# A change to a kernel

A Trainium2 kernel in raw Bass. Each change is traced through the code before it is run; then its result is given, and at the end why.

## The inputs

The reference program's inputs, by name, type and shape:

~~~text
L0_attn_x: float32 [8, 512, 256]
L0_attn_W_qkv: float32 [256, 768]
L0_attn_b_qkv: float32 [768]
L0_attn_W_proj: float32 [256, 256]
L0_attn_b_proj: float32 [256]
L0_ffn_gate_w: float32 [7, 256]
L0_ffn_expert_bias: float32 [7]
L0_ffn_sw1: float32 [256, 256]
L0_ffn_sb1: float32 [256]
L0_ffn_sw2: float32 [256, 256]
L0_ffn_sb2: float32 [256]
L0_ffn_rw1: float32 [7, 256, 256]
L0_ffn_rb1: float32 [7, 256]
L0_ffn_rw2: float32 [7, 256, 256]
L0_ffn_rb2: float32 [7, 256]
~~~

## The kernel

This version passes the check below. Parts that the changes do not touch are left out, as marked.

~~~python
# ... lines 1 to 3 stand in the diff
from concourse import mybir
F32 = mybir.dt.float32
F32R = mybir.dt.float32r
U32 = mybir.dt.uint32
I32 = mybir.dt.int32
ALU = mybir.AluOpType
ACT = mybir.ActivationFunctionType
AX = mybir.AxisListType
P = 128
B, T, C = 8, 512, 256
HEADS = 16
DH = C // HEADS
TT = T // P
NT = B * TT
CH = C // P
HH = HEADS // CH
DIST = [0] + [1 << k for k in range(T.bit_length() - 1)]
ND = len(DIST)
E = 7
SHARED = E
EPS = 1e-5
SCALE = DH ** -0.5
ROW = C + 2
BLIND = 2
TILES_B = 12
RT = (B - BLIND) * TILES_B
SLOTS = RT * P
# ... lines 31 to 44 stand in the diff
def constants():
    c = np.zeros((P, NCONST), np.float32)
    p = np.arange(P)
    def put(name, v):
# ... lines 49 to 55 stand in the diff
    put("ones", np.ones((1, P)))
    put("edges", np.arange(NT)[None] * P)
    put("tile_no", np.arange(RT)[None])
    put("lane", p[:, None])
    put("rank0", (E - 1 - np.arange(E))[None])
    put("expert", np.arange(E)[None])
    put("token2", 2 * (np.arange(NT)[None] * P + p[:, None]))
    put("row_expert", np.where(p < 2 * E, p % E, -1)[:, None])
# ... lines 64 to 70 stand in the diff
            s[d, :, ch // DH, d, ch] = 1.0
    return c, s.reshape(P, 8 * P)
def batch_plan(routed):
    steps = []
    for i in range(TILES_B + 3 if routed else 0):
        steps += [("down", i - 3)] if 0 <= i - 3 < TILES_B else []
# ... lines 77 to 99 stand in the diff
    for _ in range(2 if _s[0] == "turn" else 1 if _s[0] in ("qkv", "shared_up", "shared_down", "pv", "project") else 0):
        USE.setdefault(_s, []).append(sum(map(len, USE.values())))
USES = sum(map(len, USE.values()))
BANKS = 3
assert USES % BANKS == 0
BANK_USES = USES // BANKS
def build(nc, x, w_qkv, b_qkv, w_proj, bias_rows, gate_t, expert_bias, w1, w2, sb1, consts, spread,
# ... lines 107 to 112 left out
    with ExitStack() as ctx:
        def sb(name, shape, dt=F32):
            return ctx.enter_context(nc.sbuf_tensor(name, shape, dt))
        def bank(name):
            return ctx.enter_context(nc.psum_tensor(name, [P, 512], F32))
        def sem(name):
            return ctx.enter_context(nc.semaphore(name))
        rows = sb("rows", [P, NT, ROW])
        xnt = sb("xnt", [P, B, CH * T])
# ... lines 122 to 125 left out
        sp_r = sb("sp_r", [P, 8, P], F32R)
# ... lines 127 to 129 left out
        gate = sb("gate", [P, CH, E])
# ... lines 131 to 134 left out
        qkv = sb("qkv", [P, 6, T])
        prod = sb("prod", [P, RING, T])
        part = sb("part", [P, 2, T])
        acc = sb("acc", [P, CH, T])
# ... lines 139 to 147 left out
        ys = sb("ys", [P, 2, C])
        pick = sb("pick", [16, 4, P], F32R)
        home = sb("home", [P, 4], U32)
        homef = sb("homef", [P, 2])
        lg = part[:].rearrange("p a b -> p (a b)")[:, 0:NT * E].rearrange("p (t e) -> p t e", e=E)
        weight = sb("weight", [P, 2, NT])
        where = sb("where", [P, 2, NT], U32)
        where_pad = sb("where_pad", [P, E + TAIL], U32)
# ... lines 156 to 182 stand in the diff
        logit_done, lg_done = sem("logit_done"), sem("lg_done")
        brow_done, brow_in = sem("brow_done"), sem("brow_in")
        rank_done, count_done, gap_done, exp_done = map(sem, ("rank_done", "count_done", "gap_done", "exp_done"))
        route_done, pad_done = sem("route_done"), sem("pad_done")
        scattered = sem("scattered")
        d_full = [sem(f"d_full{i}") for i in range(BANKS)]
# ... lines 189 to 195 stand in the diff
        hs_h, hs_l = sem("hs_h"), sem("hs_l")
        sh_stored = sem("sh_stored")
        xs_in = [sem("xs_in0"), sem("xs_in1")]
        tx_done, xs_hi, xs_lo = sem("tx_done"), sem("xs_hi"), sem("xs_lo")
        up_done, gelu_done = sem("up_done"), sem("gelu_done")
        th_done, hr_hi, hr_lo = sem("th_done"), sem("hr_hi"), sem("hr_lo")
        down_done, y_made = sem("down_done"), sem("y_made")
        y_out = [sem("y_out0"), sem("y_out1")]
        home_f, home_done, pick_done = sem("home_f"), sem("home_done"), sem("pick_done")
        dve_done = sem("dve_done")
        act_turn, pool_turn, dve_turn, sp_turn = map(sem, ("act_turn", "pool_turn", "dve_turn", "sp_turn"))
        c_in = [sem("c_in0"), sem("c_in1")]
        g_parts, silu_done, sg_done, o_made = sem("g_parts"), sem("silu_done"), sem("sg_done"), sem("o_made")
        c_out = [sem("c_out0"), sem("c_out1")]
        def chunk_list():
# ... lines 211 to 225 stand in the diff
        def hold(eng, turn, s, v):
            eng.wait_ge(s, v)
            if turn is not None and not isinstance(v, int):
                eng.sem_inc(turn, 1)
        def drained(eng, turn, b, use):
            hold(eng, turn, d_free[use % BANKS], b * BANK_USES + use // BANKS + 2)
        def use_of(kind, i, j=0):
# ... lines 233 to 240 left out
        def _(sp):
            for b in range(2):
                sp.dma_start(rows[:, b * TT:(b + 1) * TT, 0:C], x_b[b]).then_inc(x_in[b], 16)
            sp.dma_start(cst[:], consts).then_inc(small_in, 16)
            sp.dma_start(bqkv[:], b_qkv).then_inc(small_in, 16)
            sp.dma_start(bs1[:], sb1).then_inc(small_in, 16)
            sp.dma_start(gate[:], gate_t.rearrange("(c p) e -> p c e", p=P)).then_inc(small_in, 16)
            sp.dma_start(ebias[:], expert_bias.rearrange("(a e) -> a e", a=1).to_broadcast([P, E])).then_inc(small_in, 16)
            sp.dma_start(sco[0:16].rearrange("p a b c -> p (a b c)")[:, 0:256], bias_rows[:, 0:C]).then_inc(brow_in, 16)
            sp.dma_start(prb[0:16].rearrange("p a b c -> p (a b c)")[:, 0:256], bias_rows[:, C:2 * C]).then_inc(brow_in, 16)
# ... lines 251 to 258 stand in the diff
                    drained(sp, sp_turn, b, use_of("shared_down", i))
                sp.dma_start(shared_b[bass.ds(b, 1)].rearrange("a p t c -> p (a t) c"), sh_out).then_inc(sh_stored, 16)
            sp.wait_ge(scattered, 16 * (2 * NT + E + TAIL - 4))
            for n in range(2):
                sp.wait_ge(y_out[n], 32)
            with sp.Fori(BLIND, B) as b:
                for kind, i in batch_plan(True):
# ... lines 266 to 271 left out
                    if kind == "shared_down" and i == 1:
                        for j in range(2):
                            drained(sp, sp_turn, b, use_of("shared_down", j))
                        sp.dma_start(shared_b[bass.ds(b, 1)].rearrange("a p t c -> p (a t) c"), sh_out)\
                            .then_inc(sh_stored, 16)
            sp.wait_ge(sh_stored, 16 * (B + 1))
            for n in range(2):
                sp.wait_ge(y_out[n], 16 * (RT // 2 + 2))
            with sp.Fori(0, B // 2) as g:
                for n in range(2):
                    hold(sp, sp_turn, c_out[n], g * 16 + 16)
                    cx, csh, cy = comb(n)
                    b = g * 2 + n
                    sp.dma_start(cx, x_b[bass.ds(b, 1)].rearrange("a p t c -> p (a t) c")).then_inc(c_in[n], 16)
                    sp.dma_start(csh, shared_b[bass.ds(b, 1)].rearrange("a p t c -> p (a t) c")).then_inc(c_in[n], 16)
                    sp.dma_start(cy, routed_b[bass.ds(b, 1)].rearrange("a p t c -> p (a t) c")).then_inc(c_in[n], 16)
            for n in range(2):
                sp.wait_ge(c_out[n], 16 * (B // 2 + 1))
# ... lines 290 to 337 stand in the diff
                                           ALU.subtract).then_inc(p_l, 1)
                    if kind == "pv" and i % ND:
                        h, d = i // ND, i % ND
                        n = h * (ND - 1) + d - 1
                        lo = DIST[d]
                        if d == 1:
                            drained(pool, None, b, use_of("pv", i - 1))
                        pool.wait_ge(part_added, b * 18 + n + 2)
                        drained(pool, None, b, use_of("pv", i))
                        pool.tensor_tensor(acc[:, h, lo:T], acc[:, h, lo:T], part[:, n % 2, lo:T],
                                           ALU.add).then_inc(part_added, 1)
                    if kind == "tx":
                        m = m0 + i
                        pool.wait_ge(down_done, m + 1)
                        pool.sem_inc(pool_turn, 1)
                        pool.tensor_copy(pick[:, i % 4, :], tile_row[:, bass.ds(m, 1)].to_broadcast([16, P]))\
                            .then_inc(pick_done, 1)
                    if kind == "down":
                        m = m0 + i
                        pool.wait_ge(home_done, m + 3)
                        pool.wait_ge(y_made, m + 2)
                        pool.sem_inc(pool_turn, 1)
                        pool.indirect_dma_start(
# ... lines 361 to 370 stand in the diff
                    cx, csh, cy = comb(n)
                    pool.wait_ge(silu_done, b + 1)
                    pool.tensor_tensor(cy[:, :, 0:C], csh, xnt[:, bass.ds(b, 1), :].rearrange("p a (t c) -> p (a t) c", c=C),
                                       ALU.mult).then_inc(sg_done, 1)
        @block.scalar
        def _(act):
# ... lines 377 to 383 stand in the diff
                src, hi, lo = chunks[n]
                act.wait_ge(raw_in[n % RING], 16 * (n // RING + 1))
# ... lines 386 to 398 stand in the diff
            act.activation(weight[:, 1, :], rk[7][:, 0:NT], ACT.Exp).then_inc(exp_done, 1)
            def batch(b, routed):
                def full(use):
                    wait(d_full[use % BANKS], b * BANK_USES + use // BANKS + 1)
                    return bank_d[use % BANKS], d_free[use % BANKS]
                m0 = (b - BLIND) * TILES_B
                for kind, i in batch_plan(routed):
                    if kind == "split":
                        act.activation(t_h[:].rearrange("p c n -> p (c n)"),
                                       xnt[:, bass.ds(b, 1), :].rearrange("p a n -> p (a n)"), ACT.Copy).then_inc(split_h, 1)
                    if kind == "qkv":
                        half, which = divmod(i, 3)
                        src, free = full(USE[kind, i][0])
                        act.activation(qkv[:, i, :], src[:], ACT.Identity,
                                       bias=bqkv[:, which * CH + half:which * CH + half + 1]).then_inc(free, 1)
                    if kind == "shared_up":
                        src, free = full(USE[kind, i][0])
                        wait(sh_stored, b * 16 + 16)
                        act.activation(hs[:, i, :], src[:], ACT.Gelu, bias=bs1[:, i:i + 1]).then_inc(free, 1)
                        if i == 1:
                            for j in range(2):
                                drained(act, act_turn, b, use_of(kind, j))
                            act.activation(t_h[:], hs[:], ACT.Copy).then_inc(hs_h, 1)
                    if kind == "shared_down":
                        src, free = full(USE[kind, i][0])
# ... lines 424 to 429 stand in the diff
                    if kind == "turn":
                        wait(normed, b * 2 + i + 1)
                        act.activation(phl[:, :, :, 0, :], prb[:], ACT.Copy).then_inc(p_h, 1)
                        for j, use in enumerate(USE[kind, i]):
                            src, free = full(use)
                            act.activation(turned[:, i, j, :], src[:], ACT.Copy).then_inc(free, 1)
                    if kind == "mix_split":
                        wait(part_added, b * 18 + 20)
                        act.activation(t_h[:], acc[:], ACT.Copy).then_inc(mix_h, 1)
                    if kind == "project":
                        src, free = full(USE[kind, i][0])
                        act.activation(xnt[:, bass.ds(b, 1), i * T:(i + 1) * T].rearrange("p a n -> p (a n)"),
                                       src[:], ACT.Copy).then_inc(free, 1)
                    m = m0 + i
                    if kind == "tx":
                        wait(tx_done, m + 3)
                        wait(up_done, m + 1)
                        act.activation(xs_h[:].rearrange("p c n -> p (c n)"), bank_tx[:, 0:C], ACT.Copy).then_inc(xs_hi, 1)
                    if kind == "up":
                        wait(up_done, m + 2)
                        wait(th_done, m + 1)
                        act.activation(hr[:], bank_up[:, 0:C], ACT.Gelu).then_inc(gelu_done, 1)
# ... lines 452 to 455 left out
                    if kind == "down":
                        wait(down_done, m + 5)
                        wait(y_out[i % 2], 16 * ((b - BLIND) * (TILES_B // 2) + i // 2 + 2))
                        act.activation(ys[:, i % 2, :], bank_down[:, 0:C], ACT.Copy).then_inc(y_made, 1)
# ... lines 460 to 463 left out
            act.sem_inc(c_out[0], 16)
            act.sem_inc(c_out[1], 16)
            with act.Fori(0, B // 2) as g:
                for n in range(2):
                    b = g * 2 + n
                    cx, csh, cy = comb(n)
                    wait(g_parts, b * 8 + 8)
                    act.activation(csh, cy[:, :, C:2 * C], ACT.Silu).then_inc(silu_done, 1)
                    wait(o_made, b + 1)
                    act.dma_start(out_b[bass.ds(b, 1)].rearrange("a p t c -> p (a t) c"), cx).then_inc(c_out[n], 16)
        @block.vector
        def _(dve):
            count = [0]
            def step(ins, base=None):
                count[0] += 1
# ... lines 479 to 485 stand in the diff
                r = raw[0:16].rearrange("p a b c -> p (a b c)")[:, 0:C]
                dst = brow[:, j * C:(j + 1) * C]
                tmp = part[0:16, 0, j * C:(j + 1) * C]
                step(dve.tensor_copy(dst, r))
                step(dve.tensor_tensor(tmp, r, dst.bitcast(F32), ALU.subtract))
                step(dve.tensor_scalar(tmp, tmp, k("row_lo")[0:16], None, ALU.mult))
                step(dve.scalar_tensor_tensor(dst, dst.bitcast(F32), k("row_hi")[0:16], tmp, ALU.mult, ALU.add))
            step(dve.tensor_scalar(part[0:16, 1, 0:P], k("ones")[0:16], k("row_expert")[0:16], None, ALU.mult))
            step(dve.tensor_scalar(dense_pick[:], part[0:16, 1, 0:P], -1.0, None, ALU.is_equal))
# ... lines 495 to 523 stand in the diff
                return a.rearrange("p (a e) -> p a e", a=1).to_broadcast([P, NT, E])
            rank, win, sel1, sel2, slot, tmp, total = map(te, rk[0:7])
            small = rk[7]
            step(dve.tensor_copy(rank, row_e(k("rank0"))))
            for s in range(1, E):
                step(dve.tensor_tensor(win[:, :, 0:E - s], lg[:, :, 0:E - s], lg[:, :, s:E], ALU.is_ge))
# ... lines 530 to 533 left out
            dve.tensor_tensor(win, sel1, sel2, ALU.add).then_inc(rank_done, 1)
# ... lines 535 to 538 left out
            dve.tensor_tensor(small[:, 0:NT], weight[:, 1, :], weight[:, 0, :], ALU.subtract).then_inc(gap_done, 1)
# ... lines 540 to 545 left out
                step(dve.tensor_tensor_scan(tmp[:, :, e], k("ones")[:, 0:NT], total[:, :, e], 0.0, ALU.mult, ALU.add))
# ... lines 547 to 559 left out
            step(dve.tensor_tensor_scan(end, k("ones")[:, 0:E], tiles, 0.0, ALU.mult, ALU.add))
# ... lines 561 to 577 left out
            step(dve.tensor_tensor(over, pad[:, 0:E], end, ALU.is_ge))
            step(dve.scalar_tensor_tensor(pad[:, 0:E], over, FAR, pad[:, 0:E], ALU.mult, ALU.add))
            step(dve.tensor_scalar(pad[:, E:], k("tail"), end[:, E - 1:E], None, ALU.add))
            step(dve.tensor_copy(where_pad[:], pad))
            dve.wait_ge(exp_done, 1)
            step(dve.tensor_scalar(small[:, 0:NT], weight[:, 1, :], 1.0, None, ALU.add))
# ... lines 584 to 590 stand in the diff
                origin = b * per + start if not isinstance(b, int) else None
                def mark(ins):
                    step(ins, origin)
                def full(use):
                    dve.wait_ge(d_full[use % BANKS], b * BANK_USES + use // BANKS + 1)
                    return bank_d[use % BANKS], d_free[use % BANKS]
                m0 = (b - BLIND) * TILES_B
                for kind, i in batch_plan(routed):
# ... lines 599 to 605 left out
                    if kind in ("product", "product_rest"):
                        for j in range(2):
                            drained(dve, None, b, use_of("qkv", 3 * i + j))
                        for d in range(ND)[:RING] if kind == "product" else range(ND)[RING:]:
                            lo = DIST[d]
                            n = i * ND + d
                            dve.wait_ge(prod_used, b * 2 * ND + n + 1)
# ... lines 613 to 619 stand in the diff
                        dve.wait_ge(s_free, b * 2 + i + 2)
                        mark(dve.tensor_reduce(red[:, 0], sco[:].rearrange("p t d h -> p t h d"), AX.X, ALU.max))
                        dve.tensor_tensor(sco[:], sco[:],
                                          red[:, 0:1].rearrange("p a t h -> p t a h").to_broadcast([P, TT, ND, HH]),
                                          ALU.subtract).then_inc(shifted, 1)
                    if kind == "soft_norm":
# ... lines 626 to 628 left out
                        dve.tensor_tensor(prb[:], prb[:],
                                          red[:, 2:3].rearrange("p a t h -> p t a h").to_broadcast([P, TT, ND, HH]),
                                          ALU.mult).then_inc(normed, 1)
                    if kind == "shared_up" and i == 1:
                        dve.wait_ge(hs_h, b + 1)
                        dve.tensor_tensor(t_l[:], hs[:], t_h[:].bitcast(F32), ALU.subtract).then_inc(hs_l, 1)
                    if kind == "pv":
                        h, d = i // ND, i % ND
                        lo = DIST[d]
                        src, free = full(USE[kind, i][0])
                        if d == 0:
                            dve.wait_ge(sh_stored, b * 16 + 32)
                            dve.wait_ge(mix_l, b + 1)
                            drained(dve, None, b, use_of("qkv", 3 * h + 2))
                            dve.tensor_tensor(acc[:, h, :], src[:], qkv[:, 3 * h + 2, :], ALU.mult).then_inc(free, 1)
                        else:
                            n = h * (ND - 1) + d - 1
                            dve.wait_ge(part_added, b * 18 + n + 1)
                            at = lo % 2
# ... lines 648 to 674 left out
            dve.sem_inc(mix_l, 1)
# ... lines 676 to 680 left out
            with dve.Fori(0, B // 2) as g:
                for n in range(2):
# ... lines 683 to 685 left out
                    for j in range(2):
                        for t in range(TT):
# ... lines 688 to 690 left out
                            ins = dve.scalar_tensor_tensor(half, half, w, other, ALU.mult, ALU.add)
                            ins.then_inc(g_parts, 1)
                        dve.wait_ge(g_parts, b * 8 + j * 4 + 4)
                    dve.wait_ge(sg_done, b + 1)
                    dve.tensor_tensor(cx, cx, cy[:, :, 0:C], ALU.add).then_inc(o_made, 1)
        @block.tensor
# ... lines 697 to 729 stand in the diff
                    for a, w in ((0, 0), (0, 1), (1, 0)):
                        mm = pe.matmul(dst, left[a](c), right[w](c), start=first and n == 0,
                                       stop=last and n == 3 * CH - 1)
                        n += 1
                return mm
            def batch(b, routed):
# ... lines 736 to 741 left out
                for kind, i in batch_plan(routed):
# ... lines 743 to 756 left out
                    if kind in ("shared_down", "project"):
# ... lines 758 to 765 left out
                        for j in range(2):
                            s = slice((2 * i + j) * P, (2 * i + j + 1) * P)
                            o = dst[:, j * C:(j + 1) * C]
                            three(o, [lambda c: t_h[:, c, s], lambda c: t_l[:, c, s]], [wh, wl], last=False)
                            mm = pe.matmul(o, dense_pick[:], bias, start=False, stop=True)
                        mm.then_inc(fullsem, 1)
                    if kind == "scores":
                        pe.wait_ge(s_free, b * 2 + i + 1)
# ... lines 774 to 784 stand in the diff
                        for j, use in enumerate(USE[kind, i]):
                            dst, fullsem = take(use)
                            n0 = (0, SECOND * 2 * HH)[j]
                            for t in range(TT):
                                mm = pe.transpose(dst[:, t * P:(t + 1) * P], flat[:, t, n0:n0 + P], ident)
                            mm.then_inc(fullsem, 1)
                    if kind == "pv":
                        h, d = i // ND, i % ND
                        if d == 0:
                            for j in range(2):
                                drained(pe, None, b, use_of("turn", h, j))
                        dst, fullsem = take(USE[kind, i][0])
                        lo = DIST[d] // 2 * 2
# ... lines 798 to 800 left out
                    if kind == "tx":
                        pe.wait_ge(xs_in[i % 2], 16 * ((b - BLIND) * (TILES_B // 2) + i // 2 + 1))
                        pe.wait_ge(xs_lo, m + 1)
                        for c in range(CH):
                            mm = pe.transpose(bank_tx[:, c * P:(c + 1) * P], xs[:, i % 2, c * P:(c + 1) * P], ident)
                        mm.then_inc(tx_done, 1)
                    if kind == "th":
                        pe.wait_ge(gelu_done, m + 2)
                        pe.wait_ge(hr_lo, m + 1)
                        for c in range(CH):
                            mm = pe.transpose(bank_th[:, c * P:(c + 1) * P], hr[:, c * P:(c + 1) * P], ident)
# ... lines 812 to 834 left out
def kernel(L0_attn_x, L0_attn_W_qkv, L0_attn_b_qkv, L0_attn_W_proj, L0_attn_b_proj, L0_ffn_gate_w,
# ... lines 836 to 841 left out
    a["b_qkv"] = np.asarray(L0_attn_b_qkv).reshape(-1, P).T
    a["sb1"] = np.asarray(L0_ffn_sb1).reshape(-1, P).T
    a["gate_t"] = np.asarray(L0_ffn_gate_w).T
    a["w1"] = np.concatenate([np.asarray(L0_ffn_rw1), np.asarray(L0_ffn_sw1)[None]])
    a["w2"] = np.concatenate([np.asarray(L0_ffn_rw2), np.asarray(L0_ffn_sw2)[None]])
    routed = np.concatenate([np.asarray(L0_ffn_rb1), np.asarray(L0_ffn_rb2)], axis=1)
# ... lines 848 to 854 stand in the diff
        args[name] = nc.dram_tensor(f"in_{name}", v.shape, F32, kind="ExternalInput").ap()
    args["out"] = nc.dram_tensor("out_x", (B, T, C), F32, kind="ExternalOutput").ap()
    args["slots_dram"] = nc.dram_tensor("slots", (SLOTS, ROW), F32, kind="Internal").ap()
    args["routed_dram"] = nc.dram_tensor("routed", (2 * B * T, C), F32, kind="Internal").ap()
    args["shared_dram"] = nc.dram_tensor("shared", (B * T, C), F32, kind="Internal").ap()
    build(nc, **args)
    r = run_bass_kernel_spmd(nc, [arrays], core_ids=[0])
    return r.results[0]["out_x"]
~~~

## The check

Each version is built for the chip and then run in the instruction-level simulator with its race detector on. The run must end, and the outputs must be finite and agree with the reference within bounds. A version can fail by a data race, a semaphore race, a deadlock, NaN or inf, wrong values, a read of memory that it has not written, or a refusal by the build. The simulator fills memory that was never written with NaN and refuses most reads of bytes that still belong to an earlier tile.

## Change 1, to the kernel above

~~~diff
--- before.py
+++ after.py
@@ -1,3 +1,4 @@
+import itertools
 from contextlib import ExitStack
 import numpy as np
 import concourse.bass as bass
@@ -31,14 +32,15 @@
 TAIL = SLOTS // P - 2 * NT
 FAR = 1.0e6
 SECOND = ND - 8
+SENDS_FIRST = 22
 RING = 4
 assert RT >= 2 * NT + E - 1 and 128 * 8 == P * 8
 CONST = {}
 _at = 0
-for _name, _n in (("ident", P), ("head_sum", HH), ("mask", TT * ND), ("before", P), ("ones", P),
+for _name, _n in (("ident", P), ("head_sum", 2 * (ND - 1) * HH + HH), ("mask", TT * ND), ("before", P), ("ones", P),
                   ("edges", NT), ("tile_no", RT), ("lane", 1), ("rank0", E), ("expert", E),
                   ("token2", NT), ("row_expert", 1), ("row_hi", 1), ("row_lo", 1), ("tail", TAIL),
-                  ("minus_half", TT)):
+                  ("minus_half", NT)):
     CONST[_name] = (_at, _n)
     _at += _n
 NCONST = _at
@@ -49,7 +51,7 @@
         at, n = CONST[name]
         c[:, at:at + n] = np.broadcast_to(np.asarray(v, np.float32), (P, n))
     put("ident", np.eye(P))
-    put("head_sum", (p[:, None] // DH == np.arange(HH)[None, :]))
+    put("head_sum", (p[:, None] // DH == np.arange(2 * (ND - 1) * HH + HH)[None, :] - (ND - 1) * HH))
     tok = np.arange(TT)[None, :, None] * P + p[:, None, None]
     put("mask", np.where(tok >= np.array(DIST)[None, None, :], 0.0, -1e30).reshape(P, -1))
     put("before", p[:, None] < p[None, :])
@@ -64,7 +66,7 @@
     put("row_hi", ((p < E) | (p == 2 * E))[:, None])
     put("row_lo", (((p >= E) & (p < 2 * E)) | (p == 2 * E + 1))[:, None])
     put("tail", np.arange(TAIL)[None] * P + p[:, None])
-    put("minus_half", np.full((1, TT), -0.5))
+    put("minus_half", np.full((1, NT), -0.5))
     s = np.zeros((8, 2, HH, 8, P), np.float32)
     for d in range(8):
         for ch in range(P):
@@ -77,23 +79,21 @@
         steps += [("th", i - 2)] if 0 <= i - 2 < TILES_B else []
         steps += [("up", i - 1)] if 0 <= i - 1 < TILES_B else []
         steps += [("tx", i)] if i < TILES_B else []
-    plan = [("split", 0)] + [("qkv", i) for i in range(3)] + [("product", 0), ("product_rest", 0)]
+    def fill(n):
+        taken = steps[:n]
+        del steps[:n]
+        return taken
+    plan = [("split", 0)] + fill(3)
+    plan += [("qkv", i) for i in range(2)] + [("product", 0)] + [("qkv", 2), ("product_rest", 0)]
     plan += [("qkv", i) for i in range(3, 6)]
-    plan += [("shared_up", 0), ("shared_up", 1)]
-    plan += [("scores", 0), ("product", 1), ("soft_max", 0)]
-    plan += steps[:9]
-    plan += [("shared_down", 0), ("shared_down", 1)]
-    plan += [("product_rest", 1), ("scores", 1), ("soft_norm", 0), ("turn", 0), ("soft_max", 1)]
-    steps = steps[9:]
-    rest = max(0, len(steps) - 2 * ND)
-    for h in range(CH):
-        for i in range(ND):
-            plan += [("pv", h * ND + i)]
-            if h == 0 and i == 0:
-                plan += [("soft_norm", 1), ("turn", 1)]
-            plan += steps[:1]
-            steps = steps[1:]
-    plan += [("mix_split", 0)] + steps + [("project", 0), ("project", 1)]
+    plan += [("scores", 0), ("score_turn", 0), ("shared_up", 0), ("product", 1), ("soft_max", 0), ("shared_up", 1)]
+    plan += fill(4)
+    plan += [("product_rest", 1), ("scores", 1), ("score_turn", 1), ("soft_norm", 0)]
+    plan += [("shared_down", 0), ("shared_down", 1), ("turn", 0), ("soft_max", 1)]
+    plan += fill(3) + [("soft_norm", 1), ("turn", 1)]
+    for n in range(CH * ND):
+        plan += [("pv", n)] + fill(2 if n % 2 else 1)
+    plan += [("mix_split", 0)] + fill(len(steps)) + [("project", 0), ("project", 1)]
     return plan
 USE = {}
 for _s in [s for s in batch_plan(False)]:
@@ -156,27 +156,32 @@
         tile_ef = sb("tile_ef", [P, RT])
         tile_ei = sb("tile_ei", [1, RT], I32)
         tile_row = sb("tile_row", [16, RT])
-        stats = sb("stats", [P, TT, 6])
-        mv = sb("mv", [P, TT, 2])
-        rstd = sb("rstd", [P, 2, TT])
+        ysf = ys[:].rearrange("p a b -> p (a b)")
+        mv = ysf[:, 0:2 * NT].rearrange("p (t a) -> p t a", a=2)
+        rstd = ysf[:, 2 * NT:4 * NT].rearrange("p (a t) -> p a t", a=2)
+        stats = ysf[:, 4 * NT:4 * NT + 6 * TT].rearrange("p (t a) -> p t a", a=6)
         def k(name):
             at, n = CONST[name]
             return cst[:, at:at + n]
         ident = k("ident")
         qf = qkv[:].rearrange("p a b -> p (a b)")
         rk = [qf[:, 1024 + i * 256:1024 + (i + 1) * 256] for i in range(8)]
-        xt_f = qkv[:, 0:CH, :]
-        xr = acc[:].rearrange("p c (t n) -> p (c t) n", n=C)
-        sh_out = xr
+        xt_f = [qkv[:, 0:CH, :], qkv[:, CH:2 * CH, :]]
+        sh_rows = acc[:].rearrange("p c (t n) -> p (c t) n", n=C)
+        xr = [sh_rows, qkv[:, 4:6, :].rearrange("p c (t n) -> p (c t) n", n=C)]
+        score_t = part
+        sh_out = sh_rows
         hs = acc
         zpad = xs[:, 0, :]
         bank_d = [bank(f"bank_d{i}") for i in range(BANKS)]
         bank_s, bank_tx, bank_up, bank_th, bank_down = map(
             bank, ("bank_s", "bank_tx", "bank_up", "bank_th", "bank_down"))
+        xt_bank = [bank_d[0:2], [bank_d[2], bank_th]]
+        logit_bank = [bank_s, bank_up]
         x_in = [sem(f"x_in{i}") for i in range(B)]
         small_in = sem("small_in")
         raw_in = [sem(f"raw_in{i}") for i in range(RING)]
-        hi_made, lo_made = sem("hi_made"), sem("lo_made")
+        hi_made, lo_early, lo_late = sem("hi_made"), sem("lo_early"), sem("lo_late")
         mv_done, rstd_done, pool_ve = sem("mv_done"), sem("rstd_done"), sem("pool_ve")
         xr_done, rows_done = sem("xr_done"), sem("rows_done")
         t_done, xt_done = sem("t_done"), sem("xt_done")
@@ -189,7 +194,7 @@
         d_free = [sem(f"d_free{i}") for i in range(BANKS)]
         split_h, split_l = sem("split_h"), sem("split_l")
         prod_ready, prod_used = sem("prod_ready"), sem("prod_used")
-        s_free = sem("s_free")
+        s_free, sums_out, s_full = map(sem, ("s_free", "sums_out", "s_full"))
         shifted, exped, normed, p_h, p_l = map(sem, ("shifted", "exped", "normed", "p_h", "p_l"))
         part_added = sem("part_added")
         mix_h, mix_l = sem("mix_h"), sem("mix_l")
@@ -211,15 +216,15 @@
             wq = w_qkv.rearrange("(c p) n -> p c n", p=P)
             for h in range(3):
                 yield (wq[:, :, h * C:(h + 1) * C], wqkv_h[:, :, h * C:(h + 1) * C], wqkv_l[:, :, h * C:(h + 1) * C])
-            for h in range(2):
-                yield (spread[:, h * 512:(h + 1) * 512], sp_r[:, 4 * h:4 * h + 4, :], None)
             yield (w_proj.rearrange("(c p) n -> p c n", p=P), wp_h[:], wp_l[:])
             for e in [SHARED] + list(range(E)):
                 yield (w1[e].rearrange("(c p) n -> p c n", p=P), w1_h[:, e], w1_l[:, e])
                 yield (w2[e].rearrange("(c p) n -> p c n", p=P), w2_h[:, e], w2_l[:, e])
         chunks = list(chunk_list())
+        chunks += [(spread[:, h * 512:(h + 1) * 512], sp_r[:, 4 * h:4 * h + 4, :], None) for h in range(2)]
         NCH = len(chunks)
-        EARLY = 8
+        EARLY = 6
+        LOWS = NCH - 2
         def staged(n, like):
             a = prod[:, n % RING, :]
             return a.rearrange("p (c n) -> p c n", c=like.shape[1]) if len(like.shape) == 3 else a
@@ -251,8 +256,12 @@
             for b in range(2, B):
                 sp.dma_start(rows[:, b * TT:(b + 1) * TT, 0:C], x_b[b]).then_inc(x_in[b], 16)
             for n, (src, hi, lo) in enumerate(chunks):
-                if n >= RING:
-                    sp.wait_ge(lo_made, n - RING + 1)
+                m = n - RING
+                if m >= 0:
+                    if m < EARLY:
+                        sp.wait_ge(lo_early, m + 1)
+                    else:
+                        sp.wait_ge(lo_late, m - EARLY + 1)
                 sp.dma_start(staged(n, src), src).then_inc(raw_in[n % RING], 16)
             with sp.Fori(0, BLIND) as b:
                 for i in range(2):
@@ -290,48 +299,41 @@
         @block.gpsimd
         def _(pool):
             pool.sem_inc(part_added, 2)
-            pool.sem_inc(rows_done, 1)
+            pool.sem_inc(rows_done, 2)
             pool.wait_ge(small_in, 80)
-            def low(n):
+            pool.wait_ge(mv_done, NT)
+            pool.tensor_scalar(rstd[:, 0, :], mv[:, :, 1], EPS, None, ALU.add).then_inc(pool_ve, 1)
+            pool.wait_ge(pool_ve, 1)
+            pool.tensor_tensor(rstd[:, 1, :], rstd[:, 0, :], k("minus_half"), ALU.pow).then_inc(rstd_done, 1)
+            with pool.Fori(0, B // 2) as g:
+                for n in range(2):
+                    b = g * 2 + n
+                    hold(pool, pool_turn, xr_done, b * TT + TT)
+                    pool.tensor_copy(rows[:, bass.ds(b * TT, TT), 0:C], xr[n]).then_inc(rows_done, 1)
+            for n in range(EARLY, LOWS):
                 src, hi, lo = chunks[n]
                 pool.wait_ge(hi_made, n + 1)
-                if lo is None:
-                    pool.wait_ge(lo_made, n)
-                    pool.sem_inc(lo_made, 1)
-                else:
-                    pool.tensor_tensor(lo, staged(n, hi), hi.bitcast(F32), ALU.subtract).then_inc(lo_made, 1)
-            for n in range(EARLY):
-                low(n)
-            with pool.Fori(0, B) as b:
-                pool.wait_ge(mv_done, b * TT + TT)
-                pool.sem_inc(pool_turn, 1)
-                pool.tensor_scalar(rstd[:, 0, :], mv[:, :, 1], EPS, None, ALU.add).then_inc(pool_ve, 1)
-                pool.wait_ge(pool_ve, b + 1)
-                pool.tensor_tensor(rstd[:, 1, :], rstd[:, 0, :], k("minus_half"), ALU.pow).then_inc(rstd_done, 1)
-                pool.wait_ge(xr_done, b * TT + TT)
-                pool.sem_inc(pool_turn, 1)
-                pool.tensor_copy(rows[:, bass.ds(b * TT, TT), 0:C], xr).then_inc(rows_done, 1)
-            for n in range(EARLY, NCH):
-                low(n)
-            pool.wait_ge(rows_done, B + 1)
+                pool.tensor_tensor(lo, staged(n, hi), hi.bitcast(F32), ALU.subtract).then_inc(lo_late, 1)
             pool.memset(zpad[:], 0.0).then_inc(pad_done, 1)
             pool.wait_ge(pad_done, 1)
             pool.memset(zpad[:, C:C + 1], FAR).then_inc(pad_done, 1)
             pool.wait_ge(route_done, 1)
-            for t in range(NT):
-                for j in range(2):
-                    pool.indirect_dma_start(
-                        slots_dram, bass.IndirectOffsetOnAxis(ap=where[:, j, t:t + 1], axis=0),
-                        rows[:, t, :], None, bounds_check=SLOTS - 1, oob_is_err=False).then_inc(scattered, 16)
+            pool.wait_ge(rows_done, B + 2)
             pool.wait_ge(pad_done, 2)
-            for n in range(E + TAIL):
-                pool.indirect_dma_start(
-                    slots_dram, bass.IndirectOffsetOnAxis(ap=where_pad[:, n:n + 1], axis=0),
-                    zpad, None, bounds_check=SLOTS - 1, oob_is_err=False)\
-                    .then_inc(y_out[n % 2] if n < 4 else scattered, 16)
-            def batch(b, routed):
+            def send(n):
+                if n < 2 * NT:
+                    at, src, signal = where[:, n % 2, n // 2:n // 2 + 1], rows[:, n // 2, :], scattered
+                else:
+                    n -= 2 * NT
+                    at, src, signal = where_pad[:, n:n + 1], zpad, y_out[n % 2] if n < 4 else scattered
+                pool.indirect_dma_start(slots_dram, bass.IndirectOffsetOnAxis(ap=at, axis=0), src, None,
+                                        bounds_check=SLOTS - 1, oob_is_err=False).then_inc(signal, 16)
+            def batch(b, routed, sends):
                 m0 = (b - BLIND) * TILES_B
                 for kind, i in batch_plan(routed):
+                    if kind == "pv":
+                        for n in itertools.islice(sends, 1):
+                            send(n)
                     if kind == "turn":
                         pool.wait_ge(p_h, b * 2 + i + 1)
                         pool.tensor_tensor(phl[:, :, :, 1, :], prb[:], phl[:, :, :, 0, :].bitcast(F32),
@@ -361,10 +363,15 @@
                             routed_dram, bass.IndirectOffsetOnAxis(ap=home[:, i % 4:i % 4 + 1], axis=0),
                             ys[:, i % 2, :], None, bounds_check=2 * NT * P - 1, oob_is_err=False)\
                             .then_inc(y_out[i % 2], 16)
-            with pool.Fori(0, BLIND) as b:
-                batch(b, False)
+            sends = iter(range(2 * NT + E + TAIL))
+            for b in range(BLIND):
+                for n in itertools.islice(sends, SENDS_FIRST):
+                    send(n)
+                batch(b, False, sends)
+            for n in sends:
+                send(n)
             with pool.Fori(BLIND, B) as b:
-                batch(b, True)
+                batch(b, True, iter(()))
             with pool.Fori(0, B // 2) as g:
                 for n in range(2):
                     b = g * 2 + n
@@ -377,7 +384,7 @@
             def wait(s, v):
                 hold(act, act_turn, s, v)
             act.sem_inc(sh_stored, 16)
-            act.sem_inc(xt_done, 1)
+            act.sem_inc(xt_done, 2 * CH * 2)
             act.sem_inc(gelu_done, 1)
             act.sem_inc(y_made, 1)
             def high(n):
@@ -386,13 +393,16 @@
                 act.activation(hi, staged(n, hi), ACT.Copy).then_inc(hi_made, 1)
             for n in range(EARLY):
                 high(n)
-            with act.Fori(0, B) as b:
-                for c in range(CH):
-                    wait(t_done, b * CH + c + 1)
+            with act.Fori(0, B // 2) as g:
+                for n in range(2):
+                    b = g * 2 + n
+                    wait(t_done, b * CH + 3 * CH)
                     wait(logit_done, b + 1)
-                    act.activation(xt_f[:, c, :], bank_d[c][:], ACT.Copy).then_inc(xt_done, 1)
-                    act.activation(xnt[:, bass.ds(b, 1), c * T:(c + 1) * T].rearrange("p a n -> p (a n)"),
-                                   bank_d[c][:], ACT.Copy).then_inc(xt_done, 1)
+                    for c in range(CH):
+                        act.activation(xt_f[n][:, c, :], xt_bank[n][c][:], ACT.Copy).then_inc(xt_done, 1)
+                    for c in range(CH):
+                        act.activation(xnt[:, bass.ds(b, 1), c * T:(c + 1) * T].rearrange("p a n -> p (a n)"),
+                                       xt_bank[n][c][:], ACT.Copy).then_inc(xt_done, 1)
             for n in range(EARLY, NCH):
                 high(n)
             act.wait_ge(gap_done, 1)
@@ -424,6 +434,9 @@
                         wait(hs_l, b + 1)
                         act.activation(sh_out[:, 2 * i:2 * i + 2, :].rearrange("p t c -> p (t c)"), src[:], ACT.Copy)\
                             .then_inc(free, 1)
+                    if kind == "score_turn":
+                        wait(prod_used, b * 2 * ND + (i + 1) * ND + RING)
+                        act.activation(score_t[0:ND * HH, i, :], bank_s[0:ND * HH, :], ACT.Copy).then_inc(sums_out, 1)
                     if kind == "soft_norm":
                         wait(shifted, b * 2 + i + 1)
                         act.activation(prb[:], sco[:], ACT.Exp, scale=SCALE).then_inc(exped, 1)
@@ -479,7 +492,9 @@
                 ins.then_inc(dve_done, 1)
                 dve.wait_ge(dve_done, count[0] if base is None else base + count[0])
             dve.sem_inc(s_free, 1)
-            dve.sem_inc(lg_done, 1)
+            dve.sem_inc(lg_done, 2)
+            def mv_of(b, t, what):
+                return mv[:, bass.ds(b * TT + t, 1), 0] if what == 0 else rstd[:, 1, bass.ds(b * TT + t, 1)]
             dve.wait_ge(small_in, 80)
             dve.wait_ge(brow_in, 32)
             for j, raw in enumerate((sco, prb)):
@@ -495,29 +510,39 @@
             before = count[0]
             for b in range(B):
                 dve.wait_ge(x_in[b], 16)
-            with dve.Fori(0, B) as b:
-                count[0] = 0
+                if b:
+                    dve.wait_ge(mv_done, b * TT)
                 for t in range(TT):
-                    at = rows[:, bass.ds(b * TT + t, 1), 0:C].rearrange("p a n -> p (a n)")
-                    dve.bn_stats(stats[:, t, :], at).then_inc(dve_done, 1)
-                hold(dve, dve_turn, dve_done, b * TT + (before + TT))
+                    count[0] += 1
+                    dve.bn_stats(stats[:, t, :], rows[:, b * TT + t, 0:C]).then_inc(dve_done, 1)
+                dve.wait_ge(dve_done, count[0])
                 for t in range(TT):
-                    dve.bn_aggr(mv[:, t, :], stats[:, t, :]).then_inc(mv_done, 1)
-                dve.wait_ge(mv_done, b * TT + TT)
-                dve.wait_ge(rstd_done, b + 1)
-                dve.wait_ge(rows_done, b + 1)
-                for t in range(TT):
-                    at = rows[:, bass.ds(b * TT + t, 1), 0:C].rearrange("p a n -> p (a n)")
-                    dve.tensor_scalar(xr[:, t, :], at, mv[:, t, 0:1], rstd[:, 1, t:t + 1], ALU.subtract, ALU.mult)\
-                        .then_inc(xr_done, 1)
-                dve.wait_ge(logit_done, b + 2)
+                    dve.bn_aggr(mv[:, b * TT + t, :], stats[:, t, :]).then_inc(mv_done, 1)
+            for n in range(EARLY):
+                src, hi, lo = chunks[n]
+                dve.wait_ge(hi_made, n + 1)
+                dve.tensor_tensor(lo, staged(n, hi), hi.bitcast(F32), ALU.subtract).then_inc(lo_early, 1)
+            dve.wait_ge(mv_done, NT)
+            dve.wait_ge(rstd_done, 1)
+            def logits(b, n):
+                dve.wait_ge(logit_done, b + 3)
                 dve.tensor_tensor(lg[:, bass.ds(b * TT, TT), :],
-                                  bank_s[:, 0:TT * 8].rearrange("p (t e) -> p t e", e=8)[:, :, 0:E],
+                                  logit_bank[n][:, 0:TT * 8].rearrange("p (t e) -> p t e", e=8)[:, :, 0:E],
                                   ebias[:].rearrange("p (a e) -> p a e", a=1).to_broadcast([P, TT, E]), ALU.add)\
                     .then_inc(lg_done, 1)
-            count[0] = before + B * TT
-            dve.wait_ge(lg_done, B + 1)
-            dve.wait_ge(rows_done, B + 1)
+            with dve.Fori(0, B // 2) as g:
+                for n in range(2):
+                    b = g * 2 + n
+                    dve.wait_ge(rows_done, b + 1)
+                    dve.wait_ge(t_done, b * CH + CH)
+                    for t in range(TT):
+                        at = rows[:, bass.ds(b * TT + t, 1), 0:C].rearrange("p a n -> p (a n)")
+                        dve.tensor_scalar(xr[n][:, t, :], at, mv_of(b, t, 0), mv_of(b, t, 1),
+                                          ALU.subtract, ALU.mult).then_inc(xr_done, 1)
+                for n in range(2):
+                    logits(g * 2 + n, n)
+            dve.wait_ge(lg_done, B + 2)
+            dve.wait_ge(rows_done, B + 2)
             def te(a):
                 return a[:, 0:NT * E].rearrange("p (t e) -> p t e", e=E)
             def row_e(a):
@@ -584,7 +609,8 @@
             step(dve.reciprocal(weight[:, 0, :], small[:, 0:NT]))
             dve.tensor_tensor(weight[:, 1, :], weight[:, 1, :], weight[:, 0, :], ALU.mult).then_inc(route_done, 1)
             dve.wait_ge(route_done, 1)
-            dve.wait_ge(lo_made, NCH)
+            dve.wait_ge(lo_late, LOWS - EARLY)
+            dve.wait_ge(hi_made, NCH)
             base_n = count[0]
             def batch(b, routed, per, start):
                 count[0] = 0
@@ -613,7 +639,7 @@
                             dve.tensor_tensor(prod[:, n % RING, lo:T], qkv[:, 3 * i, lo:T], qkv[:, 3 * i + 1, 0:T - lo],
                                               ALU.mult).then_inc(prod_ready, 1)
                     if kind == "soft_max":
-                        dve.wait_ge(prod_used, b * 2 * ND + (i + 1) * ND + RING)
+                        dve.wait_ge(s_full, b * 2 + i + 1)
                         s4 = bank_s[:, 0:TT * ND * HH].rearrange("p (t d h) -> p t d h", d=ND, h=HH)
                         msk = k("mask").rearrange("p (t d a) -> p t d a", d=ND, a=1).to_broadcast([P, TT, ND, HH])
                         dve.tensor_tensor(sco[:], s4, msk, ALU.add).then_inc(s_free, 1)
@@ -697,33 +723,41 @@
         def _(pe):
             for i in range(BANKS):
                 pe.sem_inc(d_free[i], 1)
-            pe.sem_inc(logit_done, 1)
+            pe.sem_inc(logit_done, 2)
+            pe.sem_inc(t_done, 2 * CH)
             pe.sem_inc(prod_used, RING)
             pe.sem_inc(tx_done, 2)
             pe.sem_inc(up_done, 1)
             pe.sem_inc(th_done, 1)
             pe.sem_inc(down_done, 4)
             pe.wait_ge(small_in, 80)
-            with pe.Fori(0, B) as b:
-                pe.wait_ge(xr_done, b * TT + TT)
-                pe.wait_ge(xt_done, b * 2 * CH + 1)
-                for c in range(CH):
+            with pe.Fori(0, B // 2) as g:
+                for n in range(2):
+                    b = g * 2 + n
+                    pe.wait_ge(xr_done, b * TT + TT)
+                    pe.wait_ge(xt_done, b * 2 * CH + 2 * CH)
+                    for c in range(CH):
+                        for t in range(TT):
+                            last = pe.transpose(xt_bank[n][c][:, t * P:(t + 1) * P], xr[n][:, t, c * P:(c + 1) * P],
+                                                ident)
+                        last.then_inc(t_done, 1)
+                for n in range(2):
+                    b = g * 2 + n
+                    pe.wait_ge(xt_done, b * 2 * CH + 4 * CH + CH)
+                    pe.wait_ge(lg_done, b + 1)
                     for t in range(TT):
-                        last = pe.transpose(bank_d[c][:, t * P:(t + 1) * P], xr[:, t, c * P:(c + 1) * P], ident)
-                    last.then_inc(t_done, 1)
-                pe.wait_ge(xt_done, b * 2 * CH + 2 * CH + 1)
-                pe.wait_ge(lg_done, b + 1)
-                for t in range(TT):
-                    for c in range(CH):
-                        last = pe.matmul(bank_s[:, t * 8:t * 8 + E], xt_f[:, c, t * P:(t + 1) * P], gate[:, c, :],
-                                         start=c == 0, stop=c == CH - 1)
-                last.then_inc(logit_done, 1)
+                        for c in range(CH):
+                            last = pe.matmul(logit_bank[n][:, t * 8:t * 8 + E], xt_f[n][:, c, t * P:(t + 1) * P],
+                                             gate[:, c, :], start=c == 0, stop=c == CH - 1)
+                    last.then_inc(logit_done, 1)
             pe.wait_ge(rank_done, 1)
             win = rk[1][:, 0:NT * E]
             pe.matmul(bank_s[:, 0:NT * E], k("before"), win, start=True, stop=True).then_inc(count_done, 1)
             pe.matmul(bank_tx[:, 0:NT * E], k("ones"), win, start=True, stop=True).then_inc(count_done, 1)
             pe.wait_ge(route_done, 1)
-            pe.wait_ge(lo_made, NCH)
+            pe.wait_ge(lo_early, EARLY)
+            pe.wait_ge(lo_late, LOWS - EARLY)
+            pe.wait_ge(hi_made, NCH)
             def three(dst, left, right, first=True, last=True):
                 n = 0
                 for c in range(CH):
@@ -774,11 +808,17 @@
                         for d in range(ND):
                             n = i * ND + d
                             pe.wait_ge(prod_ready, b * 2 * ND + n + 1)
-                            for t in range(TT):
-                                at = (t * ND + d) * HH
-                                mm = pe.matmul(bank_s[:, at:at + HH], prod[:, n % RING, t * P:(t + 1) * P],
-                                               k("head_sum"), start=True, stop=True)
-                            mm.then_inc(prod_used, 1)
+                            lo = DIST[d]
+                            at = (ND - 1 - d) * HH
+                            pe.matmul(bank_s[0:ND * HH, lo:T], k("head_sum")[:, at:at + ND * HH],
+                                      prod[:, n % RING, lo:T], start=d == 0, stop=d == ND - 1).then_inc(prod_used, 1)
+                    if kind == "score_turn":
+                        pe.wait_ge(sums_out, b * 2 + i + 1)
+                        for t in range(TT):
+                            at = t * ND * HH
+                            mm = pe.transpose(bank_s[:, at:at + ND * HH], score_t[0:ND * HH, i, t * P:(t + 1) * P],
+                                              ident[0:ND * HH, 0:ND * HH])
+                        mm.then_inc(s_full, 1)
                     if kind == "turn":
                         pe.wait_ge(p_l, b * 2 + i + 1)
                         flat = phl[:].rearrange("p t d a h -> p t (d a h)").bitcast(F32)
@@ -848,7 +888,7 @@
     dense = np.concatenate([np.asarray(L0_attn_b_proj), np.asarray(L0_ffn_sb2)])[None]
     a["bias_rows"] = np.concatenate([routed, routed, dense, dense])
     a["consts"], a["spread"] = constants()
-    nc = bacc.Bacc("TRN2", target_bir_lowering=False, num_devices=1, dynamic_dma_scratch_size=8192)
+    nc = bacc.Bacc("TRN2", target_bir_lowering=False, num_devices=1, dynamic_dma_scratch_size=7168)
     arrays, args = {}, {}
     for name, v in a.items():
         arrays[f"in_{name}"] = np.ascontiguousarray(v)
~~~

### Trace

1. Hunks in order.
- New constants: `SENDS_FIRST`, `head_sum` widened from 8 to 152 columns, `minus_half` from 4 to 32.
- The plan is rebuilt with `fill` and a new kind `score_turn`.
- `stats`, `mv`, `rstd` become views of `ys`. `xt_f`, `xr`, `xt_bank`, `logit_bank` become pairs over `qkv`, `acc`, `bank_d`, `bank_th`, `bank_s`, `bank_up`. `score_t` is `part`.
- `lo_made` splits into `lo_early` and `lo_late`. `sums_out` and `s_full` are new. The spread chunks go last, and `EARLY` is 6.
- SP, Pool, ACT, DVE and PE prologues run two batches per trip. Pool scatters are spread through unrolled blind batches.
- Scores accumulate as 80 rows and are transposed back. The DMA scratch falls from 8192 to 7168.

2. Space and views. `cst` grows by 144 + 28 = 172 floats, 688 bytes. The removed tensors give back 96 + 32 + 32 = 160. The net is +528 bytes, against 1024 bytes less scratch, so the total falls. The views need 64 + 64 + 24 = 152 of the 512 floats of `ys`. The first later writer is ACT at "down", behind routing. Whether a 7168-byte scratch satisfies the builder is not printed, and the Trainium skill does not say.

3. Weight chunks. There are 3 + 1 + 16 = 20 split chunks, then 2 spread: `NCH` 22, `LOWS` 20. SP at n = 4 waits `lo_early` 1, at n = 9 waits 6, at n = 10 waits `lo_late` 1, and at n = 21 has m = 17 and waits `lo_late` 12. Pool supplies 14. ACT makes chunks 0 to 5 before its loop; DVE does their lows after `bn_stats`, which needs only x loads queued earlier on SP. No cycle. The spread chunks have no low, but DVE and PE both gain `wait_ge(hi_made, NCH)`, so staging in `prod` is read before a product overwrites it.

4. Statistics. For b = 1, `dve.wait_ge(mv_done, b * TT)` orders the reuse of `stats`; `wait_ge(dve_done, count[0])` orders the `bn_aggr` reads. Pool waits `mv_done` 32, computes all 32 columns and signals `rstd_done`; DVE waits 32 and 1. The scalars `mv_of` carry a register offset; each is a `[P, 1]` F32 operand, and the combine loop's `w` appears of that sort, though its line is left out.

5. Prologue values, first trip. `rows_done` and `logit_done` start at 2, `t_done` at 4, `xt_done` at 8, `lg_done` at 2.
- b = 0: DVE needs `rows_done` 1 and `t_done` 2, both met. PE needs `xr_done` 4 and `xt_done` 4. ACT needs `t_done` 6 = 4 + 2, true only after both transposes. PE logits need `xt_done` 10 = 8 + 2, the two `xt_f` copies. DVE needs `logit_done` 3.
- b = 2: DVE needs `rows_done` 3 and `t_done` 6, so batch 0's `xr[0]` has been read by both. PE needs `xt_done` 12 = 8 + 4, so both banks are drained. ACT needs `logit_done` 3, so `xt_f[0]` is free. PE logits need `lg_done` 3.
- b = 7: PE needs `xt_done` 32, batches through 5; logits need 38.
Every wait covers exactly the preceding user of the same half. The engine orders also agree: xr 0, 1; transposes 0, 1; copies 0, 1; logits 0, 1.

6. Does anything cover batch 7's last two `xnt` copies, which the logit wait at 38 no longer includes? Those copies read `bank_d[2]` and `bank_th`. PE's next writer stands behind `wait_ge(hi_made, NCH)`, met by ACT instructions issued after the copies. The PSUM skill page gives ScalarE a strict FIFO queue, and the counted waits on `hi_made` rest on the same order. DVE reads that `xnt` only after later ACT signals. This closes, with dependence on ACT's in-order completion.

7. Aliases with routing. `rk` covers `qkv[:, 2:6]`, overlapping `xt_f[1]` and `xr[1]`. DVE waits `lg_done` B + 2 and `rows_done` B + 2, so PE and Pool have finished there. `bank_up` is last read by `logits(7, 1)`, and PE's first "up" is after `route_done`.

8. Scores. ND = 10 and HH = 8, so 80 rows. For lag d the slice begins at (9 − d)·8; column m is one where p // 16 = m − 8d, so head h lands in row 8d + h. d = 0 starts with all 512 columns; d = 9 covers 256:512 and adds zeros to other rows. Rows left of `lo` hold d = 0's zeros and the mask covers them. The slice ends at 72 + 80 = 152, inside the constant. The output is one 2 KiB bank; the PSUM page's zero region is quadrants 0 to 2, with one open group. Does the changed row order still match `s4`? The transpose of 80 × 128 into columns t·80 gives (t, d, h), exactly the view.

9. Score handshakes. ACT waits `prod_used` at b·20 + (i + 1)·10 + 4: 14 first, with 4 seeded, hence after all ten matmuls. PE then waits `sums_out` 1; DVE waits `s_full` 1; the next scores wait `s_free` 2. For b = 1, i = 1 these become 44, 4, 4 and 4. `bank_s` has one user at a time.

10. `score_t` overlaps `lg` and the pv `part`. Its first write follows products, themselves after routing. Next batch's write follows ACT's own `mix_split` wait at `part_added` b·18 + 20, all 18 Pool adds. The pv writes to `part` follow DVE `soft_max` 1, behind `s_full`, so PE has read `score_t`.

11. Plan order, as a deadlock question. DVE `product` 0 needs only qkv 0 and 1; `product_rest` 0 waits for PE scores 0. PE must pass qkv 2 to 5 first, which ACT frees without DVE. ACT then stops at `score_turn` 0, freed by PE. Half 1: `soft_max` 0 gives `s_free`, PE scores 1 lets `product_rest` 1 proceed, and ACT's `score_turn` 1 precedes its Exp 0, whose `shifted` came earlier. Turn 1 now precedes pv 0: ACT's `full` on turn 0 implies PE saw `p_l`, so `prb` and `phl` are free. Uses sum to 6 + 2 + 2 + 4 + 20 + 2 = 36, divisible by 3; both plans keep their relative order. Tile steps: 3 + 4 + 3 + 30 + 8 = 48.

12. Shared buffers. `hs` halves wait for `sh_stored`; `t_h` is rewritten after both shared_up uses drain; `acc` in pv waits for the store at b·16 + 32. SP's tile lines are left out; its printed store keeps its place after `shared_down` 1.

13. Sends. 64 + 7 + 8 = 79: batch 0 issues 22 + 20, batch 1 the remaining 37. Sources `rows` and `zpad` are stable; SP waits `scattered` 16·75 and both `y_out` at 32 before it loads `xs`. The first send follows `route_done`, `rows_done` and `pad_done`.

14. Weighing. No printed line gives a fault. The riskiest new access is ACT's write of `score_t` over `part`, closed by the `mix_split` wait and by `s_full`. Residual doubt lies with the smaller scratch and left-out lines. The forecast is a pass.

Verdict before the run: it passes the check (chance of passing: 77 in 100).

### Result

The version passed the check.

## Why change 1 passed

A near version read memory that it had not written, or went out of bounds:

~~~text
RuntimeError: Attempt to read data for psum tensor bank_d0 (id: 1) accessed memory that's uninitialized
~~~

From that version to this one:

~~~diff
--- before.py
+++ after.py
@@ -397,5 +397,5 @@
                 for n in range(2):
                     b = g * 2 + n
-                    wait(t_done, b * CH + CH)
+                    wait(t_done, b * CH + 3 * CH)
                     wait(logit_done, b + 1)
                     for c in range(CH):
@@ -535,5 +535,5 @@
                     b = g * 2 + n
                     dve.wait_ge(rows_done, b + 1)
-                    dve.wait_ge(t_done, b * CH + 1)
+                    dve.wait_ge(t_done, b * CH + CH)
                     for t in range(TT):
                         at = rows[:, bass.ds(b * TT + t, 1), 0:C].rearrange("p a n -> p (a n)")
@@ -736,5 +736,5 @@
                     b = g * 2 + n
                     pe.wait_ge(xr_done, b * TT + TT)
-                    pe.wait_ge(xt_done, b * 2 * CH + 1)
+                    pe.wait_ge(xt_done, b * 2 * CH + 2 * CH)
                     for c in range(CH):
                         for t in range(TT):
~~~

The likeliest place to break is the seeded handshake of the two-batch prologue. PE does `pe.sem_inc(t_done, 2 * CH)`, so `t_done` starts at 4, and each batch adds 2. ACT may therefore read batch b only at 4 + 2b + 2, which is `wait(t_done, b * CH + 3 * CH)`: 6 for b = 0, after both transpose groups.

The near version waited for `b * CH + CH`, 2 for b = 0, which the seed alone meets. `logit_done` is seeded with 2, so that wait of 1 passed too. DVE makes `xr` only after its early lows, the last of which needs `hi_made` 6, so ACT is already at the copy while PE lacks input. The message names `bank_d0`, printed as `xt_bank[0][0]`; the reader is likely the first `xt_f` copy.

The other two differing lines guard reuse. For b = 2, DVE's `t_done` wait goes from 5, one group of batch 0, to 6, both. PE's `xt_done` wait goes from 9, one copy, to 12, all four. What those two weak waits alone would do is not run.

The rule comes from the code: a wait for new data must count the seed plus every increment it depends on, unless another wait already covers the same work. The message supplies the unwritten read.

On a chip. No chip run of this version is shown, and a pass in the simulator leaves that open.

The trace in hindsight. The forecast was right. Step 5 decided it: "ACT needs `t_done` 6 = 4 + 2", with 12 = 8 + 4 on PE and 6 on DVE for b = 2.

Step 9 has one false number. For b = 1, i = 1 it says the values "become 44, 4, 4 and 4", the fourth being what the next scores wait for. The next scores are b = 2, i = 0 and wait for `s_free` 5; 4 is what the current scores waited for. Step 1 also names SP among the prologues that run two batches per trip; SP's prologue has no such loop, and its diff changes only the `lo_early` and `lo_late` waits before the chunk loads.

The pass settles step 14's doubt over the smaller scratch, as far as build and simulator go. Step 4 leaned on a left-out line for the form of `w`, and step 12 on SP's unprinted tile lines.

To carry over. When a loop is deepened to two buffers and its semaphores are seeded for the extra slot, recompute each wait from the seed: unless another wait already covers the same work, a wait for new data must exceed the seed by every increment up to and including that data's, and a wait for reuse must reach the last increment of the slot's previous user.
